# A change to a kernel

A Trainium2 kernel in Tile for eight cores. Each change is traced through the code before it is run; then its result is given, and at the end why.

## The inputs

From the reference program:

~~~python
kernel_name = 'mk_vit_tower_d1_tok_img768_r4_cad461'
~~~

The reference program's inputs, by name, type and shape, before any split over the cores:

~~~text
x: bfloat16 [64, 3, 96, 96]
L0_tok_ln1_g: bfloat16 [768]
L0_tok_ln1_b: bfloat16 [768]
L0_tok_W_lin: bfloat16 [768, 192]
L0_tok_b_lin: bfloat16 [192]
L0_tok_ln2_g: bfloat16 [192]
L0_tok_ln2_b: bfloat16 [192]
L0_tok_pos_embedding: bfloat16 [1, 37, 192]
L0_tok_cls_token: bfloat16 [1, 1, 192]
L0_attn_Wq: bfloat16 [192, 512]
L0_attn_Wk: bfloat16 [192, 512]
L0_attn_Wv: bfloat16 [192, 768]
L0_attn_Wrk: bfloat16 [32, 512]
L0_attn_r_w_bias: bfloat16 [8, 64]
L0_attn_r_r_bias: bfloat16 [8, 64]
L0_attn_Wo: bfloat16 [768, 192]
L0_attn_bo: bfloat16 [192]
L0_ffn_Wg: bfloat16 [192, 8]
L0_ffn_W1: bfloat16 [8, 192, 768]
L0_ffn_b1: bfloat16 [8, 768]
L0_ffn_W2: bfloat16 [8, 768, 192]
L0_ffn_b2: bfloat16 [8, 192]
~~~

## The kernel

This version passes the check below. Parts that the changes do not touch are left out, as marked.

~~~python
import numpy as np
import concourse.bass as bass
from concourse import mybir
f32 = mybir.dt.float32
bf16 = mybir.dt.bfloat16
u32 = mybir.dt.uint32
i32 = mybir.dt.int32
f16 = mybir.dt.float16
Act = mybir.ActivationFunctionType
Alu = mybir.AluOpType
AX = mybir.AxisListType
NB, T, D = 8, 37, 192
NT = NB * T
GRP = [(0, 3), (3, 3), (6, 2)]
CAP = int(1.25 * 64 * T * 2 / 8)
NREL = 2 * T - 1
ND = 2
NS = 8 - ND
def input_shard_spec():
    return {"x": (("core_a", "core_b", "hbm"), None, None, None)}
def _consts():
    import ml_dtypes
# ... lines 23 to 36 left out
    pos = np.arange(-T + 1, T, dtype=np.float32)
    pr = np.exp(np.log(T + 1) / 16).astype(np.float32)
# ... lines 39 to 48 left out
def kernel(tc, ins, outs):
# ... lines 50 to 55 left out
    RP = 8 * NREL
    rd = nc.dram_tensor("rel_scratch", [4, 128, RP], bf16)
    hd = nc.dram_tensor("h2_scratch", [NT, D], f32)
    nc.scalar.preload_act_table_set("natural_log_exp_and_others")
    from contextlib import ExitStack
    with ExitStack() as es:
        cp = es.enter_context(tc.sbuf_pool(name="cp", bufs=1))
        wk = es.enter_context(tc.sbuf_pool(name="wk", bufs=2))
        sm = es.enter_context(tc.sbuf_pool(name="sm", bufs=3))
# ... lines 65 to 70 left out
        def pmid(shape, dt, name):
            return pm_.tile(shape, dt, name=name)
        def persist(shape, dt, name):
            return cp.tile(shape, dt, name=name)
        def mmt(shape, name, dt=f32):
            return pp.tile(shape, dt, name=name, tag="mm", bufs=7)
        XN = [pa.tile([48, 1536], bf16, name=f"xn{c}") for c in range(3)]
        XW = [pa.tile([48, 6, 256], bf16, name=f"xw{c}") for c in range(3)]
        Wf = pa.tile([128, 2, 3, D], bf16, name="wlin")
# ... lines 80 to 82 left out
        ROWS = persist([42, D], bf16, "rows")
# ... lines 84 to 86 left out
        Wo = pmid([96, 8, D], bf16, "wo")
# ... lines 88 to 94 left out
        def xload(c, eng):
            base = x[0:1]
            eng.dma_start(out=XN[c][:], in_=bass.AP(base.tensor, base.offset + c * 9216, [[27648, NB], [1536, 6], [1, 1536]]))
# ... lines 98 to 119 left out
        ones = persist([128, 128], bf16, "ones")
        nc.vector.memset(ones[:], 1.0)
        wz = persist([128, 512], bf16, "wz")
# ... lines 123 to 125 left out
        XT = pa.tile([128, 6, NB, T], bf16, name="xtok")
        X2 = pa.tile([128, 6, NB, T], bf16, name="xsq")
        hnT = [pmid([96, 2, nb, 64], bf16, f"hnT{g}") for g, (b0, nb) in enumerate(GRP)]
        Q2 = [pmid([128, 4, nb, 64], bf16, f"q2{g}") for g, (b0, nb) in enumerate(GRP)]
        KZ = [pmid([128, 4, nb, 2, T], bf16, f"kz{g}") for g, (b0, nb) in enumerate(GRP)]
        rkZ = pmid([128, 4, 2, NREL], bf16, "rkz")
        RK = [pmid([128, 8, T], bf16, f"rk{j}") for j in range(4)]
        PP = [pmid([128, 8, 64], bf16, f"pp{j}") for j in range(4)]
        PL = persist([128, 3, 9], f32, "pl")
        xT = persist([97, 2, NT], bf16, "xT")
        GW = pa.tile([128, 6, D + 1], bf16, name="gw")
        nc.vector.memset(XT[:, :, :, 0:1], 0.0)
        nc.vector.memset(X2[:, :, :, 0:1], 0.0)
        pwarm = pp.tile([128, 512], f32, name="warm", tag="warm", bufs=1)
# ... lines 140 to 176 left out
        identf = persist([128, 128], f32, "identf")
# ... lines 178 to 182 left out
        WgF = persist([96, 2, 8], f32, "wgf")
# ... lines 184 to 192 left out
        tri = [persist([128, NT], bf16, f"tri{g}") for g in range(3)]
# ... lines 194 to 196 left out
        def rstd_of(var_ap, n, tag):
            l = sm.tile([128, 1], f32, name=f"ln_{tag}")
            nc.scalar.activation(l[:n], var_ap, Act.Ln, bias=epst[:n])
            yield
            r = sm.tile([128, 1], f32, name=f"rs_{tag}")
            ei = nc.scalar.activation(r[:n], l[:n], Act.Exp, scale=-0.5)
            if tag == "l4":
                e1s.append(ei)
            return r
        def heat(op, k=1):
            for _ in range(k):
                mm = nc.tensor.matmul(pwarm[:], lhsT=ones[:], rhs=wz[:], start=True, stop=True)
                tc.add_manual_dep(mm.ins, op.ins.name, mybir.DependencyInfo(mybir.DependencyClass.Sync, mybir.DependencyReason.DATA), reason="clock")
        def lnstats(src, n, tag):
            st = sm.tile([128, 6], f32, name=f"bs_{tag}")
            (heat if tag != 'l4' else (lambda o: None))(nc.vector.bn_stats(out=st[:n], in_=src))
            mv = sm.tile([128, 2], f32, name=f"mv_{tag}")
            yield
            nc.vector.bn_aggr(out=mv[:n], in_=st[:n])
            yield
            r = yield from rstd_of(mv[:n, 1:2], n, tag)
            return mv, r
# ... lines 219 to 221 left out
        V = [pmid([128, 768], bf16, f"v{j}") for j in range(4)]
        OT = [pmid([96, 8, nb * T], bf16, f"ot{g}") for g, (b0, nb) in enumerate(GRP)]
        RS = [pmid([128, 8, NREL], bf16, f"rs{j}") for j in range(4)]
# ... lines 225 to 227 left out
        PB = persist([111, D], f32, "pb")
        g2 = persist([111, D], f32, "g2")
        bo = persist([111, D], f32, "bo")
        def img(b):
            return (0, b) if b < 3 else (1, b - 3) if b < 6 else (2, b - 6)
        e1s, tanhs = [], []
        def after(a, b):
            tc.add_manual_dep(a.ins, b.ins.name, mybir.DependencyInfo(mybir.DependencyClass.NoSync, mybir.DependencyReason.DATA), reason="order")
        def drive(gens):
            gens = list(gens)
            while gens:
                nxt = []
                for gen in gens:
                    try:
                        next(gen)
                        nxt.append(gen)
                    except StopIteration:
                        pass
                gens = nxt
        def delayed(gen, k):
            for _ in range(k):
                yield
            yield from gen
        def tables():
            ps = mmt([128, 4, NREL], "ps_rk")
            for m in range(4):
                nc.tensor.matmul(ps[:, m], lhsT=Wrk[:, m * 128:(m + 1) * 128], rhs=peb, start=True, stop=True)
            for c in range(2):
                nc.scalar.copy(rkZ[c * 64:c * 64 + 64, :, c, :], ps[c * 64:c * 64 + 64])
        def rows_s():
            ps = mmt([111, D], "ps_s")
            for j in range(6):
                nc.tensor.matmul(ps[:], lhsT=ones[:, 0:111], rhs=GW[:, j, 0:D], start=(j == 0), stop=(j == 5))
            nc.scalar.copy(s_bc[:], ps[:])
        def rows_c():
            ps = mmt([111, D], "ps_c")
            nc.tensor.matmul(ps[:], lhsT=sel[3], rhs=ROWS[:], start=True, stop=False)
            for j in range(6):
                nc.tensor.matmul(ps[:], lhsT=Bl[:, j % 2, j // 2:j // 2 + 1].broadcast_to([128, 111]), rhs=Wf[:, j % 2, j // 2], start=False, stop=(j == 5))
            nc.scalar.copy(c_bc[:], ps[:])
        def rows_b():
            for i, dst in enumerate((PB, g2, bo)):
                ps = mmt([111, D], "ps_row")
                nc.tensor.matmul(ps[:], lhsT=sel[i], rhs=ROWS[:], start=True, stop=True)
                nc.scalar.copy(dst[:], ps[:])
        def tok(g):
# ... lines 274 to 283 left out
            s1 = sm.tile([128, 1], f32, name="s1")
            nc.vector.tensor_scalar(out=s1[:n], in0=ps[:n, D:D + 1], scalar1=-1.0 / 768, scalar2=None, op0=Alu.mult)
            yield
            mq = sm.tile([128, 1], f32, name="mq1")
            nc.vector.tensor_tensor(out=mq[:n], in0=s1[:n], in1=s1[:n], op=Alu.mult)
            yield
            vr = sm.tile([128, 1], f32, name="vr1")
# ... lines 291 to 294 left out
            nm = sm.tile([128, 1], f32, name="nm1")
            nc.vector.tensor_tensor(out=nm[:n], in0=s1[:n], in1=rs[:n], op=Alu.mult)
            yield
            t1 = wk.tile([111, D], f32, name="t1", bufs=3)
            heat(nc.vector.scalar_tensor_tensor(out=t1[:n], in0=s_bc[:n], scalar=nm[:n], in1=c_bc[:n], op0=Alu.mult, op1=Alu.add))
            yield
            y = wk.tile([111, D], f32, name="y", bufs=3)
# ... lines 302 to 304 left out
            yn = wk.tile([111, D], f32, name="yn")
# ... lines 306 to 311 left out
            hn = wk.tile([111, D], bf16, name="hn")
            nb_ = sm.tile([128, 1], f32, name="nb_")
# ... lines 314 to 321 left out
        def q_(g):
            b0, nb = GRP[g]
            n = nb * T
            ps = mmt([128, 4, n], "ps_q")
            for m in range(4):
                for k in range(2):
                    nc.tensor.matmul(ps[:, m], lhsT=Wq[:, k, m * 128:(m + 1) * 128], rhs=hnT[g][:, k, :, 0:T], start=(k == 0), stop=(k == 1))
            nc.vector.scalar_tensor_tensor(out=Q2[g][:, :, :, 0:T].rearrange("p m b t -> p (m b) t"), in0=ps[:].rearrange("p m (b t) -> p (m b) t", t=T), scalar=0.125, in1=rbf[:, 1, :].unsqueeze(2).broadcast_to([128, 4, n]), op0=Alu.mult, op1=Alu.add)
        def k_(g):
            b0, nb = GRP[g]
            n = nb * T
            ps = mmt([128, 4, n], "ps_k")
            for m in range(4):
                for k in range(2):
                    nc.tensor.matmul(ps[:, m], lhsT=Wk[:, k, m * 128:(m + 1) * 128], rhs=hnT[g][:, k, :, 0:T], start=(k == 0), stop=(k == 1))
            nc.scalar.copy(KZ[g][0:64, :, :, 0, :].rearrange("p m b t -> p (m b) t"), ps[0:64].rearrange("p m (b t) -> p (m b) t", t=T))
            nc.vector.tensor_copy(KZ[g][64:128, :, :, 1, :].rearrange("p m b t -> p (m b) t"), ps[64:128].rearrange("p m (b t) -> p (m b) t", t=T))
        def v_(j):
            hs2 = wk.tile([96, 2, 2, 64], bf16, name="hs2", bufs=4)
# ... lines 341 to 366 left out
        def rel_back(j):
            for i in range(2):
                base = rd[j]
                sk = bass.AP(base.tensor, base.offset + 64 * i * RP + T - 1, [[RP - 1, T], [NREL, 8], [1, T]])
                last = nc.sync.dma_start(out=RK[j][64 * i:64 * i + T], in_=sk)
            return last
        def attn(j):
            S = mmt([128, 8, T], "S")
            for i in range(2):
                r = slice(64 * i, 64 * i + 64)
                g, bi = img(2 * j + i)
                for m in range(4):
                    o = S[r, 2 * m:2 * m + 2, :]
                    nc.tensor.matmul(o, lhsT=Q2[g][:, m, bi, :], rhs=KZ[g][:, m, bi], start=(m == 0), stop=False, skip_group_check=True)
                    nc.tensor.matmul(o, lhsT=dB[:, m:m + 1].broadcast_to([128, 64]), rhs=KZ[g][:, m, bi], start=False, stop=False, skip_group_check=True)
                nc.tensor.matmul(S[r], lhsT=identb[:, r], rhs=RK[j][:], start=False, stop=True, skip_group_check=True)
            yield
            mx = sm.tile([128, 8], f32, name="mx")
            nc.vector.tensor_reduce(out=mx[:], in_=S[:], axis=AX.X, op=Alu.max)
            yield
            sd = wk.tile([128, 8, T], f32, name="sd")
            nc.vector.tensor_tensor(out=sd[:], in0=S[:], in1=mx[:].unsqueeze(2).broadcast_to([128, 8, T]), op=Alu.subtract)
            ex = wk.tile([128, 8, T], f32, name="ex")
            nc.scalar.activation(ex[:], sd[:], Act.Exp)
            yield
            su = sm.tile([128, 8], f32, name="su")
            nc.vector.tensor_reduce(out=su[:], in_=ex[:], axis=AX.X, op=Alu.add)
            ri = sm.tile([128, 8], f32, name="ri")
            nc.vector.reciprocal(ri[:], su[:])
            nc.gpsimd.tensor_tensor(out=PP[j][:, :, 0:T], in0=ex[:], in1=ri[:].unsqueeze(2).broadcast_to([128, 8, T]), op=Alu.mult)
            yield
            yield
            pt = mmt([128, 8, 64], "ptp", bf16)
            for i in range(2):
                r = slice(64 * i, 64 * i + 64)
                for hh in range(8):
                    nc.tensor.transpose(pt[r, hh, :], PP[j][r, hh, :], identb[r, r])
            PT = wk.tile([128, 8, T], bf16, name="PT")
            nc.scalar.copy(PT[:], pt[:, :, 0:T])
            yield
            for i in range(2):
                po = mmt([96, 8, T], f"po{i}")
                for hh in range(8):
                    nc.tensor.matmul(po[:, hh], lhsT=V[j][64 * i:64 * i + T, hh * 96:(hh + 1) * 96], rhs=PT[64 * i:64 * i + T, hh, :], start=True, stop=True)
                g, bi = img(2 * j + i)
                dst = OT[g][:, :, bi * T:(bi + 1) * T]
                if i == 0:
                    nc.vector.tensor_copy(dst, po[:])
                else:
                    nc.scalar.copy(dst, po[:])
        def wo(g):
            b0, nb = GRP[g]
            n = nb * T
            tsl = slice(b0 * T, b0 * T + n)
            ps = mmt([111, D], "ps_wo")
            for hh in range(8):
                nc.tensor.matmul(ps[:n], lhsT=OT[g][:, hh, :], rhs=Wo[:, hh], start=(hh == 0), stop=(hh == 7))
            yield
            nc.vector.tensor_tensor(out=h2[g][:n], in0=ps[:n], in1=hb[g][:n], op=Alu.add)
            nc.sync.dma_start(out=hd[tsl, :], in_=h2[g][:n])
            yield
            mv, rs = yield from lnstats(h2[g][:n], n, "l4")
            xf = wk.tile([111, D], f32, name="xf")
            nc.vector.tensor_scalar(out=xf[:n], in0=h2[g][:n], scalar1=mv[:n, 0:1], scalar2=rs[:n], op0=Alu.subtract, op1=Alu.mult)
            yield
            pt = mmt([96, 2, 128], "ps_xT")
            for k in range(2):
                nc.tensor.transpose(pt[:, k, 0:n], xf[:n, k * 96:(k + 1) * 96], identf[:n, :n])
            xTf = wk.tile([96, 2, 111], f32, name="xTf")
            nc.vector.tensor_copy(xTf[:, :, 0:n], pt[:, :, 0:n])
            nc.scalar.copy(xT[0:96, :, tsl], pt[:, :, 0:n])
            yield
            pg = mmt([111, 8], "ps_g")
            for k in range(2):
                nc.tensor.matmul(pg[:n], lhsT=xTf[:, k, 0:n], rhs=WgF[:, k], start=(k == 0), stop=(k == 1))
            yield
            m8 = sm.tile([128, 8], f32, name="m8")
            nc.vector.max(out=m8[:n], in_=pg[:n])
            yield
            i8 = sm.tile([128, 8], u32, name="i8")
            nc.vector.max_index(out=i8[:n], in_max=m8[:n], in_values=pg[:n])
            df = sm.tile([128, 1], f32, name="df")
            nc.vector.tensor_tensor(out=df[:n], in0=m8[:n, 1:2], in1=m8[:n, 0:1], op=Alu.subtract)
            th = sm.tile([128, 1], f32, name="th")
            tanhs.append(nc.scalar.activation(th[:n], df[:n], Act.Tanh, scale=0.5))
            yield
            i8f = sm.tile([128, 2], f32, name="i8f")
            nc.vector.tensor_copy(i8f[:n], i8[:n, 0:2])
            yield
            o1 = sm.tile([128, 8], f32, name="o1")
            nc.vector.tensor_scalar(out=o1[:n], in0=iota[:n, 0:8], scalar1=i8f[:n, 0:1], scalar2=None, op0=Alu.is_equal)
            o2 = sm.tile([128, 8], f32, name="o2")
            nc.vector.tensor_scalar(out=o2[:n], in0=iota[:n, 0:8], scalar1=i8f[:n, 1:2], scalar2=None, op0=Alu.is_equal)
            yield
            mk = sm.tile([128, 8], bf16, name="mk")
            nc.vector.tensor_tensor(out=mk[:n], in0=o1[:n], in1=o2[:n], op=Alu.add)
            Mk.append(mk)
            w0 = sm.tile([128, 1], f32, name="w0")
            nc.gpsimd.tensor_scalar(out=w0[:n], in0=th[:n], scalar1=-0.5, scalar2=0.5, op0=Alu.mult, op1=Alu.add)
            nc.gpsimd.tensor_scalar(out=PL[:n, g, 8:9], in0=w0[:n], scalar1=0.75, scalar2=None, op0=Alu.subtract)
            nc.gpsimd.tensor_tensor(out=PL[:n, g, 0:8], in0=o1[:n], in1=o2[:n], op=Alu.add)
            nc.gpsimd.tensor_copy(xb[g][:n], xf[:n])
            post.append((n, th, w0, o1, o2))
        xb = [persist([111, D], bf16, f"xb{g}") for g in range(3)]
        Mk, PM = [], []
        post = []
        rows_c()
        rows_b()
# ... lines 475 to 477 left out
        drive([delayed(toks[0], 0), delayed(toks[1], 2), delayed(toks[2], 4)])
        pa_cm.__exit__(None, None, None)
        tables()
        q_(0)
# ... lines 482 to 491 left out
        for e in range(4):
            dw = nc.sync.dma_start(out=W2[e][:].rearrange("p e k r n -> p (e k) (r n)"), in_=ins["L0_ffn_W2"][2 * e:2 * e + 2].rearrange("e (k p r) n -> p (e k) (r n)", p=128, r=2))
            after(dw, last)
        after(nc.sync.dma_start(out=b2[:], in_=ins["L0_ffn_b2"][:, :]), dw)
        for j in range(4):
            v_(j)
        drive([delayed(attn(j), j) for j in range(4)])
        iota1 = persist([128, 128], f16, "iota1")
        nc.gpsimd.tensor_scalar(out=iota1[:], in0=iota[:, 0:128], scalar1=1.0, scalar2=None, op0=Alu.add)
        xgT = persist([97, 2, NS * 128], bf16, "xgT")
        nc.gpsimd.memset(xgT[96:97], 1.0)
        S_ = [persist([111, NS, 128], bf16, f"S{g}") for g in range(3)]
        drive([delayed(wo(g), g) for g in range(3)])
        pp_cm.__exit__(None, None, None)
        pm_cm.__exit__(None, None, None)
        pb = es.enter_context(tc.sbuf_pool(name="pb", bufs=1, reuse_waits="tile"))
        G = persist([128, 8, 27], f32, "G")
        grp8 = [list(range(8))]
        with tc.collective(replica_groups=grp8, shared_outs=[G[:]], sems=1) as cc:
            (recv,) = cc.sems
            cc.remote_dma_broadcast_einops(G[:], PL[:].rearrange("p a b -> p (a b)"), remote_sem=recv, repeat="R p f -> S p R f")
            cc.wait_inc(recv, 16, acquire=[G[:]])
        pre = nc.scalar.preload_act_table_set("gelu_and_others")
        for i_ in e1s:
            after(pre, i_)
        for i_ in tanhs:
            after(i_, pre)
        pq = es.enter_context(tc.psum_pool(name="pq", bufs=1, reuse_waits="tile"))
        def pa_t(shape, name, dt=f32):
            return pq.tile(shape, dt, name=name, tag="a", bufs=4)
        def ph_t(name):
            return pq.tile([128, 2, 512], f32, name=name, tag="ph", bufs=2)
        Hd = [pb.tile([128, 6, NT], bf16, name=f"hd{e}") for e in range(ND)]
        Hs = [pb.tile([128, 6, 128], bf16, name=f"hs{e}") for e in range(NS)]
        OB = [persist([74, 2, D], bf16, f"ob{h}") for h in range(2)]
        OUTR = [pb.tile([74, 8, 2 * D], bf16, name=f"outr{h}") for h in range(2)]
        Y = [pb.tile([128, D], bf16, name=f"y{e}") for e in range(NS)]
        TT = pb.tile([128, NS, NT], bf16, name="tt")
        C = [pb.tile([128, NT], bf16, name=f"C{q}") for q in range(27)]
        Yd = [pb.tile([74, 4, D], f32, name=f"yd{e}") for e in range(ND)]
        h2P = pb.tile([74, 2, 2, D], f32, name="h2p")
        accP = pb.tile([74, 4, D], f32, name="accp")
        cs6 = [slice((m // 2) * 256 + m % 2, (m // 2) * 256 + 256, 2) for m in range(6)]
        BLK = [slice(148 * (b // 2) + b % 2, 148 * (b // 2) + 148, 2) for b in range(4)]
        nc.sync.dma_start(out=h2P[:].rearrange("p h x d -> p h (x d)"), in_=hd[:, :].rearrange("(h p x) d -> p h (x d)", h=2, x=2))
        PM = []
        for g, (b0, nb) in enumerate(GRP):
            n = nb * T
            tsl = slice(b0 * T, b0 * T + n)
            pos = pa_t([111, 8], "pos")
            for gg in range(g + 1):
                n2 = GRP[gg][1] * T
                nc.tensor.matmul(pos[:n], lhsT=tri[gg][:n2, tsl], rhs=Mk[gg][:n2], start=(gg == 0), stop=(gg == g))
            pm = sm.tile([128, 8], f32, name="pm")
            nc.vector.scalar_tensor_tensor(out=pm[:n], in0=pos[:n], scalar=1.0, in1=Mk[g][:n], op0=Alu.add, op1=Alu.mult)
            PM.append(pm)
            nc.vector.tensor_tensor(out=S_[g][:n], in0=iota1[:n].unsqueeze(1).broadcast_to([n, NS, 128]), in1=pm[:n, ND:8].unsqueeze(2).broadcast_to([n, NS, 128]), op=Alu.is_equal)
        pw = pa_t([128, NT], "pw")
        for g, (b0, nb) in enumerate(GRP):
            n = nb * T
            nc.tensor.transpose(pw[:, b0 * T:b0 * T + n], PL[:n, g, 8:9].broadcast_to([n, 128]), identf[:n, :n])
        OW = persist([128, NT], f32, "OW")
        nc.vector.tensor_copy(OW[:], pw[:])
        pc = pa_t([1, 8], "pc")
        for g in range(3):
            n = GRP[g][1] * T
            nc.tensor.matmul(pc[:], lhsT=ones[:n, 0:1], rhs=Mk[g][:n], start=(g == 0), stop=(g == 2))
        fl = persist([1, 8], i32, "fl")
        nc.vector.tensor_scalar(out=fl[:], in0=pc[:], scalar1=128.0, scalar2=None, op0=Alu.is_gt)
        NF = NS // 2
        fp = persist([1, NF], i32, "fp")
        nc.gpsimd.tensor_tensor(out=fp[:], in0=fl[:, ND:8:2], in1=fl[:, ND + 1:8:2], op=Alu.add)
        def up_d(e, c0, c1):
            for q in range(3):
                ph = ph_t("phd")
                for r in range(2):
                    nc.tensor.matmul(ph[:, r, c0:c1], lhsT=W1[:, e, 0, cs6[2 * q + r]], rhs=xT[:, 0, c0:c1], start=True, stop=False)
                    nc.tensor.matmul(ph[:, r, c0:c1], lhsT=W1[0:96, e, 1, cs6[2 * q + r]], rhs=xT[0:96, 1, c0:c1], start=False, stop=True)
                after(nc.scalar.activation(Hd[e][:, 2 * q:2 * q + 2, c0:c1], ph[:, :, c0:c1], Act.Gelu), pre)
        def w2(e, m):
            return W2[e // 2][:, e % 2, m // 2, m % 2]
        for e in range(ND):
            up_d(e, 0, 222)
        for e in range(ND):
            up_d(e, 222, NT)
        for e in range(ND):
            for b in range(4):
                py = pa_t([74, D], "pyd")
                for m in range(6):
                    nc.tensor.matmul(py[:], lhsT=Hd[e][:, m, BLK[b]], rhs=w2(e, m), start=(m == 0), stop=(m == 5))
                if b % 2:
                    nc.vector.tensor_copy(Yd[e][:, b], py[:])
                else:
                    nc.scalar.copy(Yd[e][:, b], py[:])
        W_ = NS * 128
        gx = [(k, c0, min(512, W_ - c0), pa_t([96, min(512, W_ - c0)], f"gx{k}")) for c0 in range(0, W_, 512) for k in range(2)]
        for g, (b0, nb) in enumerate(GRP):
            n = nb * T
            for k, c0, w, t in gx:
                nc.tensor.matmul(t[:], lhsT=xb[g][:n, k * 96:(k + 1) * 96], rhs=S_[g][:n, c0 // 128:(c0 + w) // 128].rearrange("p e s -> p (e s)"), start=(g == 0), stop=(g == 2))
        for k, c0, w, t in gx:
            if k == 0:
                nc.vector.tensor_copy(xgT[0:96, k, c0:c0 + w], t[:])
            else:
                nc.scalar.copy(xgT[0:96, k, c0:c0 + w], t[:])
        pgt = pa_t([8, NT], "pgt")
        for g, (b0, nb) in enumerate(GRP):
            n, th, w0, o1, o2 = post[g]
            w1 = sm.tile([128, 1], f32, name="w1")
            nc.gpsimd.tensor_scalar(out=w1[:n], in0=th[:n], scalar1=0.5, scalar2=0.5, op0=Alu.mult, op1=Alu.add)
            g1 = sm.tile([128, 8], f32, name="g1")
            nc.gpsimd.tensor_scalar(out=g1[:n], in0=o1[:n], scalar1=w0[:n], scalar2=None, op0=Alu.mult)
            g2_ = sm.tile([128, 8], f32, name="g2_")
            nc.gpsimd.tensor_scalar(out=g2_[:n], in0=o2[:n], scalar1=w1[:n], scalar2=None, op0=Alu.mult)
            gt = sm.tile([128, 8], f32, name="gt")
            nc.gpsimd.tensor_tensor(out=gt[:n], in0=g1[:n], in1=g2_[:n], op=Alu.add)
            nc.tensor.transpose(pgt[:, b0 * T:b0 * T + n], gt[:n], identf[:n, :n])
        gtT = persist([8, NT], f32, "gtT")
        nc.vector.tensor_copy(gtT[:], pgt[:])
        NA = 6
        NP = 6
        Mb = persist([128, 27, 8], bf16, "Mb")
        nc.gpsimd.tensor_copy(Mb[:, 24:27], PL[:, :, 0:8])
        Gv = G[:].rearrange("p r (a b) -> p r a b", b=9)
        Ga = persist([128, 8, 3], f32, "Ga")
        nc.vector.tensor_tensor(out=Ga[:], in0=Gv[:, :, :, 8], in1=delta[:].unsqueeze(2).broadcast_to([128, 8, 3]), op=Alu.add)
        nc.gpsimd.tensor_scalar(out=Mb[:, 0:NA].rearrange("p (r a) e -> p r a e", a=3), in0=Gv[:, 0:NA // 3, :, 0:8], scalar1=0.5, scalar2=None, op0=Alu.mult)
        nc.gpsimd.tensor_copy(Mb[:, NA:24].rearrange("p (r a) e -> p r a e", a=3), Gv[:, NA // 3:8, :, 0:8])
        hsum = persist([128, 8], f32, "hsum")
        nc.vector.tensor_reduce(out=hsum[:], in_=Mb[:, 0:NA].rearrange("p q e -> p e q"), axis=AX.X, op=Alu.add)
        hsb = persist([128, 8], bf16, "hsb")
        nc.gpsimd.tensor_copy(hsb[:], hsum[:])
        def cmp(eng, q):
            return eng.tensor_scalar(out=C[q][:], in0=OW[:], scalar1=Ga[:, q // 3, q % 3:q % 3 + 1], scalar2=None, op0=Alu.is_lt)
        for q in range(NA):
            after(nc.scalar.activation(C[q][:], OW[:], Act.Sign, scale=-1.0, bias=Ga[:, q // 3, q % 3:q % 3 + 1]), pre)
        for q in range(NA, NA + NP):
            cmp(nc.gpsimd, q)
        for q in range(NA + NP, 24):
            cmp(nc.vector, q)
        for g in range(3):
            c1 = wk.tile([128, NT], f32, name="c1")
            nc.vector.scalar_tensor_tensor(out=c1[:], in0=OW[:], scalar=PL[:, g, 8:9], in1=tri[g][:], op0=Alu.is_equal, op1=Alu.mult)
            nc.vector.scalar_tensor_tensor(out=C[24 + g][:], in0=OW[:], scalar=PL[:, g, 8:9], in1=c1[:], op0=Alu.is_lt, op1=Alu.add)
        for i in range(NS):
            e = ND + i
            ph = ph_t("ph")
            pv = ph[:].rearrange("p a b -> p (a b)").rearrange("p (m s) -> p m s", s=128)
            ss = slice(i * 128, i * 128 + 128)
            for m in range(6):
                lu = nc.tensor.matmul(pv[:, m], lhsT=W1[:, e, 0, cs6[m]], rhs=xgT[:, 0, ss], start=True, stop=False)
                lu = nc.tensor.matmul(pv[:, m], lhsT=W1[0:96, e, 1, cs6[m]], rhs=xgT[0:96, 1, ss], start=False, stop=True)
            after(nc.scalar.activation(Hs[i][:], pv[:, 0:6], Act.Gelu), pre)
        for c in range(NS // 3):
            pt = pa_t([128, 3, 298], "ptt", bf16)
            for i in range(3):
                for g, (b0, nb) in enumerate(GRP):
                    n = nb * T
                    nc.tensor.transpose(pt[:, i, g * 112:g * 112 + n], S_[g][:n, c * 3 + i, :], identb[:n, :n])
            cp_ = nc.vector.tensor_copy if c % 2 else nc.scalar.copy
            cp_(TT[:, c * 3:c * 3 + 3, 0:222].rearrange("p i (g t) -> p i g t", t=111), pt[:, :, 0:224].rearrange("p i (g t) -> p i g t", t=112)[:, :, :, 0:111])
            cp_(TT[:, c * 3:c * 3 + 3, 222:296], pt[:, :, 224:298])
        pr = pa_t([8, NT], "pr")
        for i, q in enumerate([24, 25, 26] + list(range(24))):
            mm = nc.tensor.matmul(pr[:], lhsT=Mb[:, q], rhs=C[q][:], start=(i == 0), stop=False)
            if i == 0:
                after(mm, lu)
        lr = nc.tensor.matmul(pr[:], lhsT=hsb[:], rhs=ones[:, 0:1].broadcast_to([128, NT]), start=False, stop=True)
        wkT = persist([8, NT], f32, "wkT")
        nc.vector.scalar_tensor_tensor(out=wkT[:], in0=pr[:], scalar=float(CAP), in1=gtT[:], op0=Alu.is_lt, op1=Alu.mult)
        wkTb = persist([8, NT], bf16, "wkTb")
        nc.gpsimd.tensor_copy(wkTb[:], wkT[:])
        pk = pa_t([111, 3, 8], "pkn")
        for g, (b0, nb) in enumerate(GRP):
            n = nb * T
            nc.tensor.transpose(pk[:n, g], wkT[:, b0 * T:b0 * T + n], identf[:8, :8])
        wkN = persist([111, 3, 8], bf16, "wkN")
        for g, n in ((0, 111), (2, 74)):
            nc.vector.tensor_copy(wkN[:n, g:max(g, 1) + 1], pk[:n, g:max(g, 1) + 1])
        pk = pa_t([74, 4, 8], "pkp")
        for b in range(4):
            nc.tensor.transpose(pk[:, b], wkT[:, BLK[b]], identf[:8, :8])
        wkP = persist([74, 4, 8], f32, "wkP")
        nc.vector.tensor_copy(wkP[:], pk[:])
        pws = pa_t([128, NS], "pws")
        for i in range(NS):
            for g in range(3):
                n = GRP[g][1] * T
                nc.tensor.matmul(pws[:, i:i + 1], lhsT=S_[g][:n, i, :], rhs=wkN[:n, g, ND + i:ND + i + 1], start=(g == 0), stop=(g == 2))
        ws = persist([128, NS], f32, "ws")
        nc.vector.tensor_copy(ws[:], pws[:])
        for i in range(NS):
            py = pa_t([128, D], "py")
            for m in range(6):
                mm = nc.tensor.matmul(py[:], lhsT=Hs[i][:, m, :], rhs=w2(ND + i, m), start=(m == 0), stop=(m == 5))
                after(mm, lr)
            if i % 2:
                nc.vector.tensor_scalar(out=Y[i][:], in0=py[:], scalar1=ws[:, i:i + 1], scalar2=None, op0=Alu.mult)
            else:
                nc.scalar.activation(Y[i][:], py[:], Act.Copy, scale=ws[:, i:i + 1])
        for b in range(4):
            nc.vector.scalar_tensor_tensor(out=accP[:, b], in0=Yd[0][:, b], scalar=wkP[:, b, 0:1], in1=h2P[:, b // 2, b % 2], op0=Alu.mult, op1=Alu.add)
            for e in range(1, ND):
                nc.vector.scalar_tensor_tensor(out=accP[:, b], in0=Yd[e][:, b], scalar=wkP[:, b, e:e + 1], in1=accP[:, b], op0=Alu.mult, op1=Alu.add)
        ENG = [mybir.EngineType.PE, mybir.EngineType.Activation, mybir.EngineType.Pool]
        Hf = pb.tile([128, 6, NT], bf16, name="hf")
        for f in range(NF):
            fv = nc.values_load(fp[0:1, f:f + 1], engines=ENG, min_val=0, max_val=2)
            with tc.If(fv > 0):
                pt8 = pa_t([8, NT], "pt8")
                for g, (b0, nb) in enumerate(GRP):
                    n = nb * T
                    ov = sm.tile([128, 8], f32, name="ov")
                    nc.gpsimd.tensor_scalar(out=ov[:n], in0=PM[g][:n], scalar1=128.0, scalar2=None, op0=Alu.is_gt)
                    nc.gpsimd.tensor_tensor(out=ov[:n], in0=ov[:n], in1=wkN[:n, g], op=Alu.mult)
                    nc.tensor.transpose(pt8[:, b0 * T:b0 * T + n], ov[:n], identf[:n, :n])
                oT = sm.tile([8, NT], f32, name="oT", bufs=1)
                nc.scalar.copy(oT[:], pt8[:])
                pq4 = pa_t([74, 4, 8], "pq4")
                for b in range(4):
                    nc.tensor.transpose(pq4[:, b], oT[:, BLK[b]], identf[:8, :8])
                oP = sm.tile([74, 4, 8], f32, name="oP", bufs=1)
                nc.scalar.copy(oP[:], pq4[:])
                for e in (ND + 2 * f, ND + 2 * f + 1):
                    ev = nc.values_load(fl[0:1, e:e + 1], engines=ENG, min_val=0, max_val=1)
                    with tc.If(ev > 0):
                        for m in range(6):
                            pf = pa_t([128, NT], "pf")
                            nc.tensor.matmul(pf[:], lhsT=W1[:, e, 0, cs6[m]], rhs=xT[:, 0, :], start=True, stop=False)
                            nc.tensor.matmul(pf[:], lhsT=W1[0:96, e, 1, cs6[m]], rhs=xT[0:96, 1, :], start=False, stop=True)
                            nc.scalar.activation(Hf[:, m, :], pf[:], Act.Gelu)
                        for b in range(4):
                            py = pa_t([74, D], "pyf")
                            for m in range(6):
                                nc.tensor.matmul(py[:], lhsT=Hf[:, m, BLK[b]], rhs=w2(e, m), start=(m == 0), stop=(m == 5))
                            yf = wk.tile([74, D], f32, name="yf")
                            nc.scalar.activation(yf[:], py[:], Act.Copy, scale=oP[:, b, e:e + 1])
                            nc.gpsimd.tensor_tensor(out=accP[:, b], in0=accP[:, b], in1=yf[:], op=Alu.add)
        po = [ph_t(f"po{h}") for h in range(2)]
        for b in range(4):
            nc.tensor.matmul(po[b // 2][:74, b % 2, 0:D], lhsT=wkTb[:, BLK[b]], rhs=b2[:], start=True, stop=False)
        for i in range(NS):
            for b in range(4):
                nc.tensor.matmul(po[b // 2][:74, b % 2, 0:D], lhsT=TT[:, i, BLK[b]], rhs=Y[i][:], start=False, stop=(i == NS - 1))
        of = out[:].rearrange("(r b) t d -> r (b t) d", r=8)
        for h in range(2):
            nc.vector.tensor_tensor(out=OB[h][:], in0=po[h][:74, :, 0:D], in1=accP[:, 2 * h:2 * h + 2], op=Alu.add)
            with tc.collective(replica_groups=grp8, shared_outs=[OUTR[h][:]], sems=1) as cc:
                (recv,) = cc.sems
                cc.remote_dma_broadcast_einops(OUTR[h][:], OB[h][:].rearrange("p x d -> p (x d)"), remote_sem=recv, repeat="R p f -> S p R f")
                cc.wait_inc(recv, 16, acquire=[OUTR[h][:]])
            nc.sync.dma_start(out=of[:, 148 * h:148 * h + 148].rearrange("r (p x) d -> p r (x d)", x=2), in_=OUTR[h][:])
~~~

## The check

Each version is built for the chip and then run in the instruction-level simulator with its race detector on. The run must end, and the outputs must be finite and agree with the reference within bounds. A version can fail by a data race, a semaphore race, a deadlock, NaN or inf, wrong values, a read of memory that it has not written, or a refusal by the build. The simulator fills memory that was never written with NaN and refuses most reads of bytes that still belong to an earlier tile. Tile gives a tile its slot at its first write; tiles of one tag take their slots in the order in which the code first writes them, while other ready work may be reordered; a deadlock over slots is found when the kernel is built.

## Change 1, to the kernel above

~~~diff
--- before.py
+++ after.py
@@ -414,13 +414,20 @@
                     nc.vector.tensor_copy(dst, po[:])
                 else:
                     nc.scalar.copy(dst, po[:])
+        CO = (2, 1, 1)
+        def cool(op, k):
+            for _ in range(k):
+                mm = nc.tensor.matmul(pwarm[:], lhsT=ones[:], rhs=wz[:], start=True, stop=True)
+                after(mm, op)
         def wo(g):
             b0, nb = GRP[g]
             n = nb * T
             tsl = slice(b0 * T, b0 * T + n)
             ps = mmt([111, D], "ps_wo")
             for hh in range(8):
-                nc.tensor.matmul(ps[:n], lhsT=OT[g][:, hh, :], rhs=Wo[:, hh], start=(hh == 0), stop=(hh == 7))
+                lt = nc.tensor.matmul(ps[:n], lhsT=OT[g][:, hh, :], rhs=Wo[:, hh], start=(hh == 0), stop=(hh == 7))
+            if g == 2:
+                cool(lt, CO[0])
             yield
             nc.vector.tensor_tensor(out=h2[g][:n], in0=ps[:n], in1=hb[g][:n], op=Alu.add)
             nc.sync.dma_start(out=hd[tsl, :], in_=h2[g][:n])
@@ -431,14 +438,16 @@
             yield
             pt = mmt([96, 2, 128], "ps_xT")
             for k in range(2):
-                nc.tensor.transpose(pt[:, k, 0:n], xf[:n, k * 96:(k + 1) * 96], identf[:n, :n])
+                lt = nc.tensor.transpose(pt[:, k, 0:n], xf[:n, k * 96:(k + 1) * 96], identf[:n, :n])
+            cool(lt, CO[1])
             xTf = wk.tile([96, 2, 111], f32, name="xTf")
             nc.vector.tensor_copy(xTf[:, :, 0:n], pt[:, :, 0:n])
-            nc.scalar.copy(xT[0:96, :, tsl], pt[:, :, 0:n])
+            (nc.scalar.copy if g == 0 else nc.gpsimd.tensor_copy)(xT[0:96, :, tsl], pt[:, :, 0:n] if g == 0 else xTf[:, :, 0:n])
             yield
             pg = mmt([111, 8], "ps_g")
             for k in range(2):
-                nc.tensor.matmul(pg[:n], lhsT=xTf[:, k, 0:n], rhs=WgF[:, k], start=(k == 0), stop=(k == 1))
+                lt = nc.tensor.matmul(pg[:n], lhsT=xTf[:, k, 0:n], rhs=WgF[:, k], start=(k == 0), stop=(k == 1))
+            cool(lt, CO[2])
             yield
             m8 = sm.tile([128, 8], f32, name="m8")
             nc.vector.max(out=m8[:n], in_=pg[:n])
@@ -459,7 +468,8 @@
             nc.vector.tensor_scalar(out=o2[:n], in0=iota[:n, 0:8], scalar1=i8f[:n, 1:2], scalar2=None, op0=Alu.is_equal)
             yield
             mk = sm.tile([128, 8], bf16, name="mk")
-            nc.vector.tensor_tensor(out=mk[:n], in0=o1[:n], in1=o2[:n], op=Alu.add)
+            mkl = nc.vector.tensor_tensor(out=mk[:n], in0=o1[:n], in1=o2[:n], op=Alu.add)
+            mkis.append(mkl)
             Mk.append(mk)
             w0 = sm.tile([128, 1], f32, name="w0")
             nc.gpsimd.tensor_scalar(out=w0[:n], in0=th[:n], scalar1=-0.5, scalar2=0.5, op0=Alu.mult, op1=Alu.add)
@@ -468,7 +478,7 @@
             nc.gpsimd.tensor_copy(xb[g][:n], xf[:n])
             post.append((n, th, w0, o1, o2))
         xb = [persist([111, D], bf16, f"xb{g}") for g in range(3)]
-        Mk, PM = [], []
+        Mk, PM, mkis = [], [], []
         post = []
         rows_c()
         rows_b()
@@ -518,7 +528,9 @@
             after(i_, pre)
         pq = es.enter_context(tc.psum_pool(name="pq", bufs=1, reuse_waits="tile"))
         def pa_t(shape, name, dt=f32):
-            return pq.tile(shape, dt, name=name, tag="a", bufs=4)
+            return pq.tile(shape, dt, name=name, tag="a", bufs=3)
+        def pb_t(shape, name):
+            return pq.tile(shape, f32, name=name, tag="b", bufs=1)
         def ph_t(name):
             return pq.tile([128, 2, 512], f32, name=name, tag="ph", bufs=2)
         Hd = [pb.tile([128, 6, NT], bf16, name=f"hd{e}") for e in range(ND)]
@@ -534,30 +546,32 @@
         cs6 = [slice((m // 2) * 256 + m % 2, (m // 2) * 256 + 256, 2) for m in range(6)]
         BLK = [slice(148 * (b // 2) + b % 2, 148 * (b // 2) + 148, 2) for b in range(4)]
         nc.sync.dma_start(out=h2P[:].rearrange("p h x d -> p h (x d)"), in_=hd[:, :].rearrange("(h p x) d -> p h (x d)", h=2, x=2))
+        gt3 = persist([111, 3, 8], f32, "gt3")
         PM = []
+        pos = pb_t([111, 4, 8], "pos")
         for g, (b0, nb) in enumerate(GRP):
             n = nb * T
             tsl = slice(b0 * T, b0 * T + n)
-            pos = pa_t([111, 8], "pos")
             for gg in range(g + 1):
                 n2 = GRP[gg][1] * T
-                nc.tensor.matmul(pos[:n], lhsT=tri[gg][:n2, tsl], rhs=Mk[gg][:n2], start=(gg == 0), stop=(gg == g))
+                nc.tensor.matmul(pos[:n, g], lhsT=tri[gg][:n2, tsl], rhs=Mk[gg][:n2], start=(gg == 0), stop=(gg == g))
             pm = sm.tile([128, 8], f32, name="pm")
-            nc.vector.scalar_tensor_tensor(out=pm[:n], in0=pos[:n], scalar=1.0, in1=Mk[g][:n], op0=Alu.add, op1=Alu.mult)
+            after(nc.vector.scalar_tensor_tensor(out=pm[:n], in0=pos[:n, g], scalar=1.0, in1=Mk[g][:n], op0=Alu.add, op1=Alu.mult), mkis[2])
             PM.append(pm)
-            nc.vector.tensor_tensor(out=S_[g][:n], in0=iota1[:n].unsqueeze(1).broadcast_to([n, NS, 128]), in1=pm[:n, ND:8].unsqueeze(2).broadcast_to([n, NS, 128]), op=Alu.is_equal)
-        pw = pa_t([128, NT], "pw")
+        for g in range(3):
+            n = GRP[g][1] * T
+            nc.tensor.matmul(pos[0:1, 3], lhsT=ones[:n, 0:1], rhs=Mk[g][:n], start=(g == 0), stop=(g == 2))
+        fl = persist([1, 8], i32, "fl")
+        nc.vector.tensor_scalar(out=fl[:], in0=pos[0:1, 3], scalar1=128.0, scalar2=None, op0=Alu.is_gt)
+        for g in range(3):
+            n = GRP[g][1] * T
+            sl = nc.vector.tensor_tensor(out=S_[g][:n], in0=iota1[:n].unsqueeze(1).broadcast_to([n, NS, 128]), in1=PM[g][:n, ND:8].unsqueeze(2).broadcast_to([n, NS, 128]), op=Alu.is_equal)
+        pw = pb_t([128, NT], "pw")
         for g, (b0, nb) in enumerate(GRP):
             n = nb * T
             nc.tensor.transpose(pw[:, b0 * T:b0 * T + n], PL[:n, g, 8:9].broadcast_to([n, 128]), identf[:n, :n])
         OW = persist([128, NT], f32, "OW")
         nc.vector.tensor_copy(OW[:], pw[:])
-        pc = pa_t([1, 8], "pc")
-        for g in range(3):
-            n = GRP[g][1] * T
-            nc.tensor.matmul(pc[:], lhsT=ones[:n, 0:1], rhs=Mk[g][:n], start=(g == 0), stop=(g == 2))
-        fl = persist([1, 8], i32, "fl")
-        nc.vector.tensor_scalar(out=fl[:], in0=pc[:], scalar1=128.0, scalar2=None, op0=Alu.is_gt)
         NF = NS // 2
         fp = persist([1, NF], i32, "fp")
         nc.gpsimd.tensor_tensor(out=fp[:], in0=fl[:, ND:8:2], in1=fl[:, ND + 1:8:2], op=Alu.add)
@@ -583,18 +597,16 @@
                     nc.vector.tensor_copy(Yd[e][:, b], py[:])
                 else:
                     nc.scalar.copy(Yd[e][:, b], py[:])
-        W_ = NS * 128
-        gx = [(k, c0, min(512, W_ - c0), pa_t([96, min(512, W_ - c0)], f"gx{k}")) for c0 in range(0, W_, 512) for k in range(2)]
+        gx = [pa_t([96, 512], f"gx{k}") for k in range(2)]
+        gy = pa_t([96, 2, 256], "gy")
         for g, (b0, nb) in enumerate(GRP):
             n = nb * T
-            for k, c0, w, t in gx:
-                nc.tensor.matmul(t[:], lhsT=xb[g][:n, k * 96:(k + 1) * 96], rhs=S_[g][:n, c0 // 128:(c0 + w) // 128].rearrange("p e s -> p (e s)"), start=(g == 0), stop=(g == 2))
-        for k, c0, w, t in gx:
-            if k == 0:
-                nc.vector.tensor_copy(xgT[0:96, k, c0:c0 + w], t[:])
-            else:
-                nc.scalar.copy(xgT[0:96, k, c0:c0 + w], t[:])
-        pgt = pa_t([8, NT], "pgt")
+            for k in range(2):
+                xl = xb[g][:n, k * 96:(k + 1) * 96]
+                nc.tensor.matmul(gx[k][:], lhsT=xl, rhs=S_[g][:n, 0:4].rearrange("p e s -> p (e s)"), start=(g == 0), stop=(g == 2))
+                nc.tensor.matmul(gy[:, k], lhsT=xl, rhs=S_[g][:n, 4:6].rearrange("p e s -> p (e s)"), start=(g == 0 and k == 0), stop=(g == 2), skip_group_check=True)
+        xc = [nc.vector.tensor_copy(xgT[0:96, 0, 0:512], gx[0][:]), nc.scalar.copy(xgT[0:96, 1, 0:512], gx[1][:])]
+        xc.append(nc.vector.tensor_copy(xgT[0:96, :, 512:768], gy[:]))
         for g, (b0, nb) in enumerate(GRP):
             n, th, w0, o1, o2 = post[g]
             w1 = sm.tile([128, 1], f32, name="w1")
@@ -603,11 +615,7 @@
             nc.gpsimd.tensor_scalar(out=g1[:n], in0=o1[:n], scalar1=w0[:n], scalar2=None, op0=Alu.mult)
             g2_ = sm.tile([128, 8], f32, name="g2_")
             nc.gpsimd.tensor_scalar(out=g2_[:n], in0=o2[:n], scalar1=w1[:n], scalar2=None, op0=Alu.mult)
-            gt = sm.tile([128, 8], f32, name="gt")
-            nc.gpsimd.tensor_tensor(out=gt[:n], in0=g1[:n], in1=g2_[:n], op=Alu.add)
-            nc.tensor.transpose(pgt[:, b0 * T:b0 * T + n], gt[:n], identf[:n, :n])
-        gtT = persist([8, NT], f32, "gtT")
-        nc.vector.tensor_copy(gtT[:], pgt[:])
+            nc.gpsimd.tensor_tensor(out=gt3[:n, g], in0=g1[:n], in1=g2_[:n], op=Alu.add)
         NA = 6
         NP = 6
         Mb = persist([128, 27, 8], bf16, "Mb")
@@ -623,16 +631,21 @@
         nc.gpsimd.tensor_copy(hsb[:], hsum[:])
         def cmp(eng, q):
             return eng.tensor_scalar(out=C[q][:], in0=OW[:], scalar1=Ga[:, q // 3, q % 3:q % 3 + 1], scalar2=None, op0=Alu.is_lt)
+        acs, dcs = [], []
         for q in range(NA):
-            after(nc.scalar.activation(C[q][:], OW[:], Act.Sign, scale=-1.0, bias=Ga[:, q // 3, q % 3:q % 3 + 1]), pre)
+            acs.append(nc.scalar.activation(C[q][:], OW[:], Act.Sign, scale=-1.0, bias=Ga[:, q // 3, q % 3:q % 3 + 1]))
+            after(acs[-1], pre)
         for q in range(NA, NA + NP):
             cmp(nc.gpsimd, q)
         for q in range(NA + NP, 24):
-            cmp(nc.vector, q)
+            dcs.append(cmp(nc.vector, q))
         for g in range(3):
             c1 = wk.tile([128, NT], f32, name="c1")
             nc.vector.scalar_tensor_tensor(out=c1[:], in0=OW[:], scalar=PL[:, g, 8:9], in1=tri[g][:], op0=Alu.is_equal, op1=Alu.mult)
             nc.vector.scalar_tensor_tensor(out=C[24 + g][:], in0=OW[:], scalar=PL[:, g, 8:9], in1=c1[:], op0=Alu.is_lt, op1=Alu.add)
+        after(xc[1], acs[-1])
+        after(xc[0], dcs[5])
+        after(dcs[0], sl)
         for i in range(NS):
             e = ND + i
             ph = ph_t("ph")
@@ -651,48 +664,41 @@
             cp_ = nc.vector.tensor_copy if c % 2 else nc.scalar.copy
             cp_(TT[:, c * 3:c * 3 + 3, 0:222].rearrange("p i (g t) -> p i g t", t=111), pt[:, :, 0:224].rearrange("p i (g t) -> p i g t", t=112)[:, :, :, 0:111])
             cp_(TT[:, c * 3:c * 3 + 3, 222:296], pt[:, :, 224:298])
-        pr = pa_t([8, NT], "pr")
-        for i, q in enumerate([24, 25, 26] + list(range(24))):
-            mm = nc.tensor.matmul(pr[:], lhsT=Mb[:, q], rhs=C[q][:], start=(i == 0), stop=False)
-            if i == 0:
-                after(mm, lu)
-        lr = nc.tensor.matmul(pr[:], lhsT=hsb[:], rhs=ones[:, 0:1].broadcast_to([128, NT]), start=False, stop=True)
-        wkT = persist([8, NT], f32, "wkT")
-        nc.vector.scalar_tensor_tensor(out=wkT[:], in0=pr[:], scalar=float(CAP), in1=gtT[:], op0=Alu.is_lt, op1=Alu.mult)
-        wkTb = persist([8, NT], bf16, "wkTb")
-        nc.gpsimd.tensor_copy(wkTb[:], wkT[:])
-        pk = pa_t([111, 3, 8], "pkn")
-        for g, (b0, nb) in enumerate(GRP):
-            n = nb * T
-            nc.tensor.transpose(pk[:n, g], wkT[:, b0 * T:b0 * T + n], identf[:8, :8])
+        pr = pb_t([128, 3, 8], "pr")
+        pi = 0
+        for i, q in enumerate([24, 25, 26] + list(range(24)) + [27]):
+            for g, (b0, nb) in enumerate(GRP):
+                w = 128 if g < 2 else nb * T
+                mm = nc.tensor.matmul(pr[:w, g], lhsT=ones[:, 0:w] if q == 27 else C[q][:, b0 * T:b0 * T + w], rhs=hsb[:] if q == 27 else Mb[:, q], start=(i == 0 and g == 0), stop=(i == 27), skip_group_check=True)
+                if i == 0:
+                    after(mm, lu)
+        lr = mm
+        wkF = persist([111, 3, 8], f32, "wkF")
+        for n, a in ((111, slice(0, 2)), (74, slice(2, 3))):
+            nc.vector.scalar_tensor_tensor(out=wkF[:n, a], in0=pr[:n, a], scalar=float(CAP), in1=gt3[:n, a], op0=Alu.is_lt, op1=Alu.mult)
         wkN = persist([111, 3, 8], bf16, "wkN")
-        for g, n in ((0, 111), (2, 74)):
-            nc.vector.tensor_copy(wkN[:n, g:max(g, 1) + 1], pk[:n, g:max(g, 1) + 1])
-        pk = pa_t([74, 4, 8], "pkp")
-        for b in range(4):
-            nc.tensor.transpose(pk[:, b], wkT[:, BLK[b]], identf[:8, :8])
-        wkP = persist([74, 4, 8], f32, "wkP")
-        nc.vector.tensor_copy(wkP[:], pk[:])
-        pws = pa_t([128, NS], "pws")
+        for n, a in ((111, slice(0, 2)), (74, slice(2, 3))):
+            nc.vector.tensor_copy(wkN[:n, a], wkF[:n, a])
+        pws = pb_t([128, NS], "pws")
         for i in range(NS):
             for g in range(3):
                 n = GRP[g][1] * T
                 nc.tensor.matmul(pws[:, i:i + 1], lhsT=S_[g][:n, i, :], rhs=wkN[:n, g, ND + i:ND + i + 1], start=(g == 0), stop=(g == 2))
         ws = persist([128, NS], f32, "ws")
         nc.vector.tensor_copy(ws[:], pws[:])
-        for i in range(NS):
-            py = pa_t([128, D], "py")
-            for m in range(6):
-                mm = nc.tensor.matmul(py[:], lhsT=Hs[i][:, m, :], rhs=w2(ND + i, m), start=(m == 0), stop=(m == 5))
-                after(mm, lr)
-            if i % 2:
-                nc.vector.tensor_scalar(out=Y[i][:], in0=py[:], scalar1=ws[:, i:i + 1], scalar2=None, op0=Alu.mult)
-            else:
-                nc.scalar.activation(Y[i][:], py[:], Act.Copy, scale=ws[:, i:i + 1])
+        pk = pb_t([8, NT], "pkt")
+        for g, (b0, nb) in enumerate(GRP):
+            n = nb * T
+            nc.tensor.transpose(pk[:, b0 * T:b0 * T + n], wkF[:n, g], identf[:n, :n])
+        wkT = persist([8, NT], f32, "wkT")
+        nc.scalar.copy(wkT[:], pk[:])
+        wkTb = persist([8, NT], bf16, "wkTb")
+        nc.gpsimd.tensor_copy(wkTb[:], wkT[:])
+        pk = pb_t([74, 4, 8], "pkp")
         for b in range(4):
-            nc.vector.scalar_tensor_tensor(out=accP[:, b], in0=Yd[0][:, b], scalar=wkP[:, b, 0:1], in1=h2P[:, b // 2, b % 2], op0=Alu.mult, op1=Alu.add)
-            for e in range(1, ND):
-                nc.vector.scalar_tensor_tensor(out=accP[:, b], in0=Yd[e][:, b], scalar=wkP[:, b, e:e + 1], in1=accP[:, b], op0=Alu.mult, op1=Alu.add)
+            nc.tensor.transpose(pk[:, b], wkT[:, BLK[b]], identf[:8, :8])
+        wkP = persist([74, 4, 8], f32, "wkP")
+        nc.vector.tensor_copy(wkP[:], pk[:])
         ENG = [mybir.EngineType.PE, mybir.EngineType.Activation, mybir.EngineType.Pool]
         Hf = pb.tile([128, 6, NT], bf16, name="hf")
         for f in range(NF):
@@ -703,7 +709,7 @@
                     n = nb * T
                     ov = sm.tile([128, 8], f32, name="ov")
                     nc.gpsimd.tensor_scalar(out=ov[:n], in0=PM[g][:n], scalar1=128.0, scalar2=None, op0=Alu.is_gt)
-                    nc.gpsimd.tensor_tensor(out=ov[:n], in0=ov[:n], in1=wkN[:n, g], op=Alu.mult)
+                    nc.gpsimd.tensor_tensor(out=ov[:n], in0=ov[:n], in1=wkF[:n, g], op=Alu.mult)
                     nc.tensor.transpose(pt8[:, b0 * T:b0 * T + n], ov[:n], identf[:n, :n])
                 oT = sm.tile([8, NT], f32, name="oT", bufs=1)
                 nc.scalar.copy(oT[:], pt8[:])
@@ -726,7 +732,20 @@
                                 nc.tensor.matmul(py[:], lhsT=Hf[:, m, BLK[b]], rhs=w2(e, m), start=(m == 0), stop=(m == 5))
                             yf = wk.tile([74, D], f32, name="yf")
                             nc.scalar.activation(yf[:], py[:], Act.Copy, scale=oP[:, b, e:e + 1])
-                            nc.gpsimd.tensor_tensor(out=accP[:, b], in0=accP[:, b], in1=yf[:], op=Alu.add)
+                            nc.gpsimd.tensor_tensor(out=h2P[:, b // 2, b % 2], in0=h2P[:, b // 2, b % 2], in1=yf[:], op=Alu.add)
+        for i in range(NS):
+            py = pa_t([128, D], "py")
+            for m in range(6):
+                mm = nc.tensor.matmul(py[:], lhsT=Hs[i][:, m, :], rhs=w2(ND + i, m), start=(m == 0), stop=(m == 5))
+                after(mm, lr)
+            if i % 2:
+                nc.vector.tensor_scalar(out=Y[i][:], in0=py[:], scalar1=ws[:, i:i + 1], scalar2=None, op0=Alu.mult)
+            else:
+                nc.scalar.activation(Y[i][:], py[:], Act.Copy, scale=ws[:, i:i + 1])
+        for b in range(4):
+            nc.vector.scalar_tensor_tensor(out=accP[:, b], in0=Yd[0][:, b], scalar=wkP[:, b, 0:1], in1=h2P[:, b // 2, b % 2], op0=Alu.mult, op1=Alu.add)
+            for e in range(1, ND):
+                nc.vector.scalar_tensor_tensor(out=accP[:, b], in0=Yd[e][:, b], scalar=wkP[:, b, e:e + 1], in1=accP[:, b], op0=Alu.mult, op1=Alu.add)
         po = [ph_t(f"po{h}") for h in range(2)]
         for b in range(4):
             nc.tensor.matmul(po[b // 2][:74, b % 2, 0:D], lhsT=wkTb[:, BLK[b]], rhs=b2[:], start=True, stop=False)
@@ -736,8 +755,10 @@
         of = out[:].rearrange("(r b) t d -> r (b t) d", r=8)
         for h in range(2):
             nc.vector.tensor_tensor(out=OB[h][:], in0=po[h][:74, :, 0:D], in1=accP[:, 2 * h:2 * h + 2], op=Alu.add)
-            with tc.collective(replica_groups=grp8, shared_outs=[OUTR[h][:]], sems=1) as cc:
-                (recv,) = cc.sems
-                cc.remote_dma_broadcast_einops(OUTR[h][:], OB[h][:].rearrange("p x d -> p (x d)"), remote_sem=recv, repeat="R p f -> S p R f")
-                cc.wait_inc(recv, 16, acquire=[OUTR[h][:]])
+        with tc.collective(replica_groups=grp8, shared_outs=[OUTR[0][:], OUTR[1][:]], sems=2) as cc:
+            for h in range(2):
+                cc.remote_dma_broadcast_einops(OUTR[h][:], OB[h][:].rearrange("p x d -> p (x d)"), remote_sem=cc.sems[h], repeat="R p f -> S p R f")
+            for h in range(2):
+                cc.wait_inc(cc.sems[h], 16, acquire=[OUTR[h][:]])
+        for h in range(2):
             nc.sync.dma_start(out=of[:, 148 * h:148 * h + 148].rearrange("r (p x) d -> p r (x d)", x=2), in_=OUTR[h][:])
~~~

### Trace

1. Hunks in order.
   - `cool` adds PE matmuls into `pwarm` after `lt`, with counts `CO`.
   - The `xT` copy for g=1,2 moves to Pool and reads `xTf`.
   - `mkis` collects the `mk` adds.
   - Tag `a` goes from 4 to 3 buffers, and a new tag `b` has 1.
   - `pos` becomes one tile `[111,4,8]` that also holds the counts, and `S_` comes after `fl`.
   - `gx` becomes two tiles plus `gy`.
   - `gt3` replaces `gt`, `pgt` and `gtT`.
   - New `after` edges tie `xc`, `acs`, `dcs` and `sl`.
   - `pr` is transposed to `[128,3,8]`. `wkF` is new, and `wkT` and `wkP` are derived from it.
   - The Y matmuls and `accP` move behind the `If` blocks. The overflow add goes into `h2P`.
   - The last two collectives merge into one with `sems=2`.

2. PSUM space. `ph` is `[128,2,512]` f32, 4096 B, so 2 banks, times 2 buffers gives 4. Tag `a` has 3 and `b` has 1, for 8 banks in all. `gx` is 512*4 = 2048 B, `gy` is 2*256*4 = 2048 B, `pr` is 96 B, `pw` and `pkt` are 1184 B, and `ptt` is 3*298*2 = 1788 B. Every tile fits one bank.

3. `cool`. Does it touch a tile already gone? `pwarm` sits in `pp`, which exits after `drive([delayed(wo(g), g) ...])`, and `cool` runs only inside `wo`. `ones` and `wz` were written long before. Each matmul has `start=True, stop=True`, all on PE. The edge is NoSync on the same engine, from an older instruction. No cycle is formed.

4. Pool copy into `xT`. GpSimd cannot access PSUM (the Trainium skill, the PSUM page). For g=1,2 the source is `xTf[:, :, 0:n]`, which is SBUF and written by `tensor_copy(xTf[:, :, 0:n], pt...)` just above. Only g=0 reads `pt`, and it does so on ScalarE. Shapes [96,2,n] agree. `xTf` has two buffers. The third waits on g=0's readers, which need nothing of g=2.

5. `pos` in one bank. Trips: g=0 has one matmul (start and stop). g=1 has gg=0 start and gg=1 stop. g=2 has gg=0 start, gg=1, and gg=2 stop. Column group 3 has three matmuls with M=1. A start clears the bits of the whole bank over the written quadrants. Could g=2's start clear g=1's bits between g=1's two matmuls? That requires PE to run g=2's first before g=1's second, if `Mk[1]` is late. Same-bank TensorE writes within one tile keep queue order. Moreover the DVE read `in0=pos[:n, g]` of g=1 lies between them in the code: g=2's matmul is a later PE write to a bank that DVE reads, and the read needs g=1 finished. At each start the earlier group is therefore closed, and data in other columns is not erased.

6. The edge `after(...scalar_tensor_tensor..., mkis[2])`. `mkis` is filled once per `wo`, so index 2 exists, and `wo` ran before. `mk` of g=2 depends on `pp` tiles only, never on `pos`. This edge adds delay and cannot close a loop.

7. Counts. `pos[0:1, 3]` is [1,8], written by `ones[:n, 0:1]` with `Mk[g][:n]`. `fl` reads exactly it. `PM[g][:n, ND:8]` is written before `S_`. `pm` has 3 buffers and 3 live tiles.

8. Tag `b` order: `pos`, `pw`, `pr`, `pws`, `pkt`, `pkp`. Each must be released before the next first write.
   - `pos`: three `pm` ops and `fl`, all before `pw`.
   - `pw`: the `OW` copy, before `pr`.
   - `pr`: two `wkF` ops, before `pws`.
   - `pws`: the `ws` copy, whose matmuls need `wkN` from `wkF`.
   - `pkt`: the `wkT` copy, before `pkp`.

   No reader of an earlier tile needs a later one, so one buffer suffices.

9. Tag `a` order: 8 `pyd`, `gx0`, `gx1`, `gy`, 2 `ptt`, the tiles in the `If`s, 6 `py`. `gx0`, `gx1` and `gy` are open together and use exactly 3 slots. Their first writes in the loop at g=0 are `gx[0]`, `gy`, `gx[1]`. `gy` comes second, but no later tile is needed before all three have slots, and each slot freed by a `pyd` is released by a copy that waits only for its own matmuls. No lock.

10. `gy` bits. g=0,k=0 has start True, M=96, so quadrants 0–2 are cleared over the bank. g=0,k=1 has no start: its columns 256..511 have clear bits and are overwritten. g=1 and g=2 accumulate on both. `gy[:, k]` is [96,256] and rhs `S_[g][:n, 4:6]` is [n,256]. The copy into `xgT[0:96, :, 512:768]` is [96,2,256]. Columns 0:512 come from `gx[0]` and `gx[1]`, so all 768 are written.

11. Edges that point from early code to late code. `after(xc[1], acs[-1])`: the Sign for q=5 needs `OW`, `Ga` and `pre`. `Ga` needs `G`, whose collective needs `PL`. None reads `xgT` or a tag-`a` tile. `after(xc[0], dcs[5])`: compare q=17 needs `OW`, `Ga` and, through the DVE order, `sl`. `sl` needs `PM`. Each `C[q]` has its own tile, so no slot ties it to `xc`. Does `ptt` (the next tag-`a` user) block them? It comes after `xc`, and nothing in `dcs` or `acs` waits for it. There is no cycle. An edge from earlier to later code also exists as `after(i_, pre)` for `tanhs`.

12. `pr` transposed. The list has 3+24+1 = 28 entries, and index 27 has q=27. Slices: g=0 uses columns 0:128, g=1 111:239, g=2 222:296 (w=74); the last is exactly 296. The start at i=0,g=0 has M=128 and clears all four quadrants. g=1 and g=2 at i=0 then overwrite columns 8:16 and 16:24, and later trips add. q=27 picks `ones[:, 0:w]` and `hsb[:]`, and the conditional avoids `C[27]` and `Mb[:, 27]`. The sum over p of C[p,t]*Mb[p,e] is the old product transposed, and `hsb` adds the same constant per expert. Rows 111..127 hold the neighbour's tokens but are never read, since `pr[:n, a]` stops at 111 or 74.

13. `gt3`: `gt3[:n, g]` is written for n = 111, 111, 74. It is read as `[:111, 0:2]` and `[:74, 2:3]`, only written bytes. `wkF` and `wkN` are written over the same regions, and the transposes use `wkF[:n, g]`. `pkt` columns 0:111, 111:222 and 222:296 fill all of `wkT`. `wkTb` and `wkP` follow from it.

14. The `If` body. Pool reads `wkF[:n, g]`, SBUF f32. The add targets `h2P[:, b // 2, b % 2]`, [74,192], filled by the DMA from `hd`. `accP` afterwards reads the same slice for the same b, so the total equals the old one. DVE reads `h2P` after the blocks, a tracked dependence like the former `accP` one.

15. Y after the `If`s. `py` reuses tag-`a` slots that tiles inside the `If`s used. Before those, the slots were held by `ptt` and by `gx0`, `gx1` or `gy`, whose readers are done independently. `after(mm, lr)` now names an instruction ahead of the `If` blocks, on the same engine and already past. The printed lines give no cycle. How the builder treats such an edge across the `If` blocks is not visible here.

16. Final collective. Both `OB[h]` are written before it. Each broadcast has its own `cc.sems[h]`, and each wait acquires its own `OUTR[h]`, so one broadcast's arrivals cannot meet the other's wait. The output DMAs follow the waits.

17. Weighing. No step ended in a fault. The riskiest new access is the `pr` accumulation of three groups in one bank. It is closed by `start=(i == 0 and g == 0)` with w=128, which clears every quadrant first. The leftover doubt lies with the edge across the `If` blocks and the merged collective. The forecast is that the version will pass.

Verdict before the run: it passes the check (chance of passing: 80 in 100).

### Result

The version passed the check.

## Why change 1 passed

A near version read memory that it had not written, or went out of bounds:

~~~text
concourse.bass_interp.WorkerFailure: Worker process crashed during simulation: 1 (exit code 1), 2 (exit code 1), 3 (exit code 1), 4 (exit code 1), 5 (exit code 1), 6 (exit code 1), 7 (exit code 1), 8 (exit code 1)
Worker 1 raised RuntimeError: Attempt to read data for psum tensor pr_1619 (id: 97) accessed memory that's potentially conflicting with
- pw_1285 (line 533, id: 65)
(The other workers' errors are in this exception's `raised`, and on stderr.)
~~~

From that version to this one:

~~~diff
--- before.py
+++ after.py
@@ -548,5 +548,4 @@
         nc.sync.dma_start(out=h2P[:].rearrange("p h x d -> p h (x d)"), in_=hd[:, :].rearrange("(h p x) d -> p h (x d)", h=2, x=2))
         gt3 = persist([111, 3, 8], f32, "gt3")
-        nc.gpsimd.memset(gt3[:], 0.0)
         PM = []
         pos = pb_t([111, 4, 8], "pos")
@@ -676,7 +675,9 @@
         lr = mm
         wkF = persist([111, 3, 8], f32, "wkF")
-        nc.vector.scalar_tensor_tensor(out=wkF[:], in0=pr[:111], scalar=float(CAP), in1=gt3[:], op0=Alu.is_lt, op1=Alu.mult)
+        for n, a in ((111, slice(0, 2)), (74, slice(2, 3))):
+            nc.vector.scalar_tensor_tensor(out=wkF[:n, a], in0=pr[:n, a], scalar=float(CAP), in1=gt3[:n, a], op0=Alu.is_lt, op1=Alu.mult)
         wkN = persist([111, 3, 8], bf16, "wkN")
-        nc.vector.tensor_copy(wkN[:], wkF[:])
+        for n, a in ((111, slice(0, 2)), (74, slice(2, 3))):
+            nc.vector.tensor_copy(wkN[:n, a], wkF[:n, a])
         pws = pb_t([128, NS], "pws")
         for i in range(NS):
~~~

The place where this version could most easily break is the third group of `pr`. The tile is `[128, 3, 8]`, but for g=2 the matmul writes `pr[:w, g]` with w = 2*37 = 74, so columns 16 to 23 hold no matmul output on partitions 74 to 110. Tag `b` has one buffer, and those bytes were last written through `pw`, which is `[128, NT]` and filled on all 128 partitions.

The near version read `in0=pr[:111]` in one instruction, all three groups at 111 rows. The message names exactly that pair: a read of `pr_1619` that conflicts with `pw_1285`. The message gives no partitions, but this is the only instruction printed that reads `pr`, and rows 74 to 110 of group 2 are the only bytes it reads that no `pr` matmul wrote.

This version reads `pr[:n, a]` with `(111, slice(0, 2)), (74, slice(2, 3))`. Groups 0 and 1 have w=128, so 111 rows are covered; group 2 stops at 74. The same bounds on `gt3`, `wkF` and `wkN` keep every later read inside written bytes, so the dropped `memset` of `gt3` is not missed.

The rule, that most reads of an earlier tile's bytes are refused, comes from the stated check and the message. The `memset` did not help, because it covered `gt3`, not `pr`.

On a chip. No chip run of this version is shown, and a pass in the simulator leaves that open.

The trace in hindsight. The forecast was right. Step 13 decided it: it checked `[:111, 0:2]` and `[:74, 2:3]` against what is written, though it spelled this out only for `gt3`; step 12 gave the `pr` side with w=74 and "stops at 111 or 74".

Step 11 is loose: "through the DVE order, `sl`" is false as stated, since the edge `after(dcs[0], sl)` names `dcs[0]`, q=12, while q=17 is `dcs[5]`; no printed line ties q=17 to `sl`. The absence of a cycle stands. Step 6 is loose too: `mk` does not depend on `pp` tiles only, since it adds `o1` and `o2`, which are SBUF tiles of `sm`; that nothing it needs comes from `pos` holds.

Step 17 named the accumulation start in `pr` as the riskiest access; the near run shows the read extent was the riskier part. The result settles the doubts of steps 15 and 17 on the edge across the `If` blocks and the merged collective, in the simulator only.

To carry over. When groups of unequal row counts share one PSUM tile in a reused slot, check that each read stops at the rows its own group's matmul wrote, because the rest still belongs to the slot's earlier tile.
